# A change to a kernel

A Trainium2 kernel in Tile. Each change is traced through the code before it is run; then its result is given, and at the end why.

## The kernel

This version passes the check below.

~~~python
from contextlib import ExitStack
from itertools import chain
import concourse.bass as bass
import concourse.tile as tile
from concourse import mybir
from concourse._compat import with_exitstack
from concourse.bass import ds, ts
from concourse.masks import make_identity
F32 = mybir.dt.float32
BF16 = mybir.dt.bfloat16
AF = mybir.ActivationFunctionType
ALU = mybir.AluOpType
AX = mybir.AxisListType
PSUM = bass.MemoryType.PSUM
DRAM = bass.MemoryType.DRAM
P = 128
C = 256
KC = C // P
L = 1024
HL = 512
NG = 16
HEADS, DH = 4, 32
INNER = HEADS * DH
NJ = L // P
DI = 512
ND = DI // P
NS = 64
RANK = 16
CONV = 4
TB = 512
NT = L // TB
SLOTS = 16
UNITS = ND * NT * 4 * 8
_COLS = {}
_n = 0
for _name, _w in (
    ("b_out", KC), ("b_ff2", KC), ("g1", KC), ("beta1", KC), ("g2", KC), ("beta2", KC),
    ("b_ff1", 1), ("conv_b", ND), ("dt_b", ND), ("D", ND),
    ("conv_w", ND * CONV), ("rel_h", KC * 32), ("rel_w", KC * 32), ("A_log", ND * NS),
):
    _COLS[_name] = (_n, _w)
    _n += _w
NV = _n
@with_exitstack
def attention_then_scan_kernel(
    ctx: ExitStack,
    tc: tile.TileContext,
    x: bass.AP,
    pos: bass.AP,
    w_qk: bass.AP,
    w_v: bass.AP,
    w_out: bass.AP,
    w_ff1: bass.AP,
    w_ff2: bass.AP,
    w_gate: bass.AP,
    w_in: bass.AP,
    w_x: bass.AP,
    w_dt: bass.AP,
    w_o: bass.AP,
    gate_bias: bass.AP,
    vecs: bass.AP,
    out: bass.AP,
):
    nc = tc.nc
    B = x.shape[0]
    def pool(name, bufs, **kw):
        return ctx.enter_context(tc.tile_pool(name=name, bufs=bufs, **kw))
    const = pool("const", 1)
    wts = pool("wts", 1)
    wide = pool("wide", 9)
    half = pool("half", 4)
    ptp = pool("ptp", 4)
    small = pool("small", 2)
    dutp = pool("dutp", 6)
    blk = pool("blk", 2)
    hst = pool("hst", 1)
    dram = pool("dram", 2, space=DRAM)
    dram1 = pool("dram1", 1, space=DRAM)
    aps = pool("aps", 4, space=PSUM)
    yps = pool("yps", 1, space=PSUM)
    accp = pool("accp", 1, space=PSUM)
    mm = pool("mm", 2, space=PSUM)
    def psum(name, dims=P):
        return mm.tile([P, HL], F32, name=name, tag="mm")[:dims]
    def work(name, n=L):
        return wide.tile([P, L + 2 + CONV], F32, name=name, tag="wide")[:, :n]
    def hwork(name):
        return half.tile([P, HL], F32, name=name, tag="half")
    def hs(h):
        return ts(h, HL)
    vec = const.tile([P, NV], F32, name="vec")
    nc.sync.dma_start(vec, vecs)
    def col(name, i=0, n=1):
        o, w = _COLS[name]
        assert i + n <= w
        return vec[:, o + i : o + i + n]
    gate_b = const.tile([1, C], F32, name="gate_b")
    nc.sync.dma_start(gate_b, gate_bias)
    one_row = const.tile([1, P], F32, name="one_row")
    nc.vector.memset(one_row, 1.0)
    ident = const.tile([P, P], F32, name="ident")
    make_identity(nc, ident)
    avg = const.tile([P, P], F32, name="avg")
    nc.vector.memset(avg, 1.0 / C)
    eps = const.tile([P, 1], F32, name="eps")
    nc.vector.memset(eps, 1e-5)
    cwh = const.tile([P, ND * CONV], F32, name="cwh")
    nc.vector.tensor_scalar(cwh, col("conv_w", 0, ND * CONV), 0.5, None, ALU.mult)
    cbh = const.tile([P, ND], F32, name="cbh")
    nc.vector.tensor_scalar(cbh, col("conv_b", 0, ND), 0.5, None, ALU.mult)
    a_neg = work("a_neg", ND * NS)
    nc.scalar.activation(a_neg, col("A_log", 0, ND * NS), AF.Exp)
    nc.vector.tensor_scalar(a_neg, a_neg, -1.0, None, ALU.mult)
    acol = const.tile([P, DI // 2], F32, name="acol")
    a2 = work("a2", 2 * P).rearrange("p (j n i) -> p j n i", j=2, i=2)
    for k in range(ND):
        ps = psum("acol_ps")[:, :64].rearrange("p (q s) -> p q s", q=4)
        nc.vector.memset(a2, 0.0)
        for j in range(2):
            nc.vector.tensor_copy(a2[:, j, :, j], a_neg[:, ts(k, NS)])
        for j in range(2):
            nc.tensor.matmul(
                ps, a2[:, j].rearrange("p n i -> p (n i)"),
                ident.rearrange("p (q j s) -> p q j s", q=4, j=2)[:, :, j],
                start=(j == 0), stop=(j == 1),
            )
        nc.scalar.copy(acol[:, ts(k, 64)].rearrange("p (q s) -> p q s", q=4), ps)
    pick = const.tile([P, 8, NS, 2], BF16, name="pick")
    for e in range(2):
        some = ident[ds(64 * e, 48), ds(64 * e, 48)].rearrange("p (r j i) -> p r i j", r=3, j=2)
        one = work("one", 16).rearrange("p (i j) -> p i j", j=2)[ds(64 * e, 48)]
        nc.vector.tensor_tensor(one, some[:, 0], some[:, 1], ALU.add)
        nc.vector.tensor_tensor(one, one, some[:, 2], ALU.add)
        nc.vector.tensor_copy(
            pick[ds(64 * e, 48)], one.unsqueeze(2).to_broadcast([48, 8, NS, 2])
        )
    par = const.tile([P, 2], F32, name="par")
    for j in range(2):
        nc.vector.tensor_reduce(par[:, j : j + 1], ident[:, j:P:2], AX.X, ALU.add)
    turn = const.tile([P, 4, 2, 64], F32, name="turn")
    nc.vector.memset(turn, 0.0)
    grid = ident.rearrange("p (m r) -> p m r", r=8)
    for e in range(4):
        for j in range(2):
            v = turn[:, e, j].rearrange("p (m e) -> p m e", e=4)[:, :, e]
            nc.vector.tensor_copy(v, grid[:, :, 2 * e + j])
    dsel = const.tile([P, ND, 2, 32], F32, name="dsel")
    nc.vector.memset(dsel, 0.0)
    one = work("one", 32).rearrange("p (j s) -> p j s", j=2)
    nc.vector.tensor_reduce(
        one, ident.rearrange("p (q j s) -> p j s q", q=4, j=2), AX.X, ALU.add
    )
    for k in range(ND):
        nc.vector.tensor_scalar(dsel[:, k, :, :16], one, col("D", k), None, ALU.mult)
    ones = dram1.tile([1, L], F32, name="ones", tag="ones")
    t = work("ones_s")[:1]
    nc.vector.memset(t, 1.0)
    nc.sync.dma_start(ones, t)
    rel = dram1.tile([C, L], F32, name="rel", tag="rel")
    for k in range(KC):
        t = work("rel_s").rearrange("p (i j) -> p i j", j=32)
        rh = col("rel_h", 32 * k, 32).unsqueeze(1).to_broadcast([P, 32, 32])
        rw = col("rel_w", 32 * k, 32).unsqueeze(2).to_broadcast([P, 32, 32])
        nc.vector.tensor_copy(t, rh)
        nc.vector.tensor_tensor(t, t, rw, ALU.add)
        nc.sync.dma_start(rel[ts(k, P), :], t)
    def weights(*specs):
        w = wts.tile([P, 4672], F32, name="w", tag="w")
        at, views = 0, []
        for src, k in specs:
            n = src.shape[-1]
            if k == 0:
                v = w[: src.shape[0], at : at + n]
                nc.sync.dma_start(v, src)
                at += n
            else:
                v = w[:, at : at + k * n].rearrange("p (k e) -> p k e", k=k)
                nc.sync.dma_start(v, src.rearrange("(k p) e -> p k e", p=P))
                at += k * n
            views.append(v)
        return views
    def grouped(ap):
        return ap.rearrange("p (h g t) -> p h g t", g=NG, t=2)
    def over_group(s):
        return s.unsqueeze(1).unsqueeze(3).to_broadcast([P, L // (2 * NG), NG, 2])
    def group_norm(src, dst):
        def sum_of(part, s, k):
            view = part.rearrange("p (h g t) -> p g h t", g=NG, t=2)
            nc.vector.tensor_reduce(s[:, k, :], view, AX.XY, ALU.add)
        def mean_of(s, name):
            m = psum(f"{name}_ps")[:, :NG]
            for k in range(KC):
                nc.tensor.matmul(m, avg, s[:, k, :], start=(k == 0), stop=(k == KC - 1))
            return m
        per = C / (C * L / NG)
        s = small.tile([P, KC, NG], F32, name="gn_s", tag="gn_s")
        sum_of(src[0], s, 0)
        yield 1.2
        sum_of(src[1], s, 1)
        m = mean_of(s, "gn_m")
        yield 1.2
        s = small.tile([P, KC, NG], F32, name="gn_q", tag="gn_s")
        qs = []
        nc.vector.tensor_scalar(m, m, per, None, ALU.mult)
        for k in range(KC):
            nc.vector.tensor_tensor(grouped(dst[k]), grouped(src[k]), over_group(m), ALU.subtract)
            q = work("gn_sq")
            nc.scalar.activation(q, dst[k], AF.Square)
            qs.append(q)
            yield 1.2
        sum_of(qs[0], s, 0)
        yield 1.2
        sum_of(qs[1], s, 1)
        del qs, q
        v = mean_of(s, "gn_v")
        yield 1.2
        nc.scalar.activation(v, v, AF.Ln, bias=eps, scale=per)
        nc.scalar.activation(v, v, AF.Exp, scale=-0.5)
        yield 1.5
        for k in range(KC):
            nc.vector.tensor_tensor(grouped(dst[k]), grouped(dst[k]), over_group(v), ALU.mult)
            yield 1.2
    def layer_norm(src, dst, g, b):
        def mean_of(parts, name):
            m = psum(name)
            for k in range(KC):
                nc.tensor.matmul(m, avg, parts[k], start=(k == 0), stop=(k == KC - 1))
            return m
        def centre(h, m):
            qs = []
            for k in range(KC):
                d = dst[k][:, hs(h)]
                nc.vector.tensor_tensor(d, src[k][:, hs(h)], m, ALU.subtract)
                q = hwork("ln_sq")
                nc.scalar.activation(q, d, AF.Square)
                qs.append(q)
            return qs
        m = mean_of([t[:, hs(0)] for t in src], "ln_m")
        yield 1
        q0 = centre(0, m)
        m = mean_of([t[:, hs(1)] for t in src], "ln_m")
        yield 1.2
        q1 = centre(1, m)
        vs = [mean_of(q0, "ln_v")]
        yield 1.2
        vs.append(mean_of(q1, "ln_v"))
        yield 1
        for v in vs:
            nc.scalar.activation(v, v, AF.Ln, bias=eps)
        for v in vs:
            nc.scalar.activation(v, v, AF.Exp, scale=-0.5)
        yield 2
        for h in range(2):
            for k in range(KC):
                d = dst[k][:, hs(h)]
                nc.vector.tensor_tensor(d, d, vs[h], ALU.mult)
                nc.scalar.activation(d, d, AF.Identity, bias=col(b, k), scale=col(g, k))
            yield 1.2
    state = [dict() for _ in range(B)]
    def load_x(b, src):
        xs = []
        for k in range(KC):
            t = work("xs")
            nc.sync.dma_start(t, src[ts(k, P), :])
            xs.append(t)
        return xs
    def store(dst, tiles):
        for k, t in enumerate(tiles):
            nc.sync.dma_start(dst[ts(k, P), :], t)
    def attention_layer(b):
        wqk_s, wv_s, wout_s, wff1_s, wff2_s = weights(
            (w_qk, KC), (w_v, KC), (w_out, 1), (w_ff1, KC), (w_ff2, 1)
        )
        xs = load_x(b, x[b])
        tok = load_x(b, pos)
        yield 1
        gn = [work("gn") for _ in range(KC)]
        yield from group_norm(xs, gn)
        for k in range(KC):
            nc.vector.tensor_tensor(tok[k], tok[k], gn[k], ALU.add)
            yield 1.4
        kept = dram.tile([C, L], F32, name="kept", tag="kept")
        store(kept, tok)
        xn = [work("xn") for _ in range(KC)]
        yield from layer_norm(tok, xn, "g1", "beta1")
        vv = []
        for g in range(2):
            t = work("vv").rearrange("p (j h e) -> p j h e", j=NJ // 2, h=HEADS)
            nc.vector.memset(t[:, :, :, DH:], 1.0)
            ps = psum("v_ps").rearrange("p (j e) -> p j e", j=NJ // 2)
            for j in range(NJ // 2):
                for k in range(KC):
                    nc.tensor.matmul(
                        ps[:, j, :], xn[k][:, ts(g * (NJ // 2) + j, P)], wv_s[:, k, :],
                        start=(k == 0), stop=(k == KC - 1),
                    )
            nc.scalar.copy(t[:, :, :, :DH], ps.rearrange("p j (h d) -> p j h d", h=HEADS))
            vv.append(t)
            yield 1
        def query_key(pair):
            qa, ka = work("qa"), work("ka")
            for e in range(2):
                nc.sync.dma_start(ka[2 * DH * e + DH : 2 * DH * e + DH + 1], ones)
            for hf in range(2):
                ps = psum("qk_ps")
                for k in range(KC):
                    nc.tensor.matmul(
                        ps, wqk_s[:, k, ts(pair, P)], xn[k][:, hs(hf)],
                        start=(k == 0), stop=(k == KC - 1),
                    )
                for e in range(2):
                    o = 2 * DH * e
                    nc.scalar.activation(
                        qa[o : o + DH, hs(hf)], ps[o : o + DH], AF.Copy, scale=DH**-0.5
                    )
                    nc.scalar.copy(ka[o : o + DH, hs(hf)], ps[o + DH : o + 2 * DH])
                    yield 1
            return qa, ka
        ao = sums = None
        av = None
        def evacuate(pair, hf, e):
            h, o = 2 * pair + e, 2 * DH * e
            nc.scalar.copy(ao[ts(h, DH), hs(hf)], av[o : o + DH])
            nc.scalar.copy(sums[ts(h, DH), hs(hf)], av[o + DH : o + 2 * DH])
        for pair in range(HEADS // 2):
            qa, ka = yield from query_key(pair)
            mx = small.tile([P, 2, NJ, 2], F32, name="mx", tag="mx")
            waiting = []
            def maxima():
                for s, e, c, hf in waiting:
                    nc.vector.tensor_reduce(mx[:, e, c, hf : hf + 1], s, AX.X, ALU.max)
                waiting.clear()
            for c in range(NJ):
                for hf in range(2):
                    maxima()
                    for e in range(2):
                        r = ds(2 * DH * e, DH)
                        s = psum("s_ps")
                        nc.tensor.matmul(s, qa[r, ts(c, P)], ka[r, hs(hf)], start=True, stop=True)
                        waiting.append((s, e, c, hf))
                    yield 1.2
            maxima()
            neg = small.tile([P, 2, NJ], F32, name="neg", tag="neg")
            nc.vector.tensor_reduce(neg, mx, AX.X, ALU.max, negate=True)
            for e in range(2):
                o = 2 * DH * e + DH
                for hf in range(2):
                    row = psum("row_ps", 1)
                    for c in range(NJ // 2):
                        i = hf * (NJ // 2) + c
                        nc.tensor.matmul(
                            row[:, ts(c, P)], neg[:, e, i : i + 1], ident, start=True, stop=True
                        )
                    nc.scalar.copy(qa[o : o + 1, hs(hf)], row)
                yield 1.2
            if pair == 0:
                ao, sums = work("ao"), work("sums")
            for hf in range(2):
                pts = []
                def values(j):
                    for e in range(2):
                        nc.tensor.matmul(
                            av[ts(e, 2 * DH)],
                            vv[j // (NJ // 2)][:, j % (NJ // 2), 2 * pair + e, :], pts[e],
                            start=(j == 0), stop=(j == NJ - 1),
                        )
                    pts.clear()
                for j in range(NJ):
                    if j == 1:
                        av = accp.tile([P, HL], F32, name="av", tag="av")
                    if pts:
                        values(j - 1)
                    for e in range(2):
                        r = ds(2 * DH * e, DH + 1)
                        s = psum("st_ps")
                        nc.tensor.matmul(s, ka[r, ts(j, P)], qa[r, hs(hf)], start=True, stop=True)
                        pt = ptp.tile([P, HL], F32, name="pt", tag="pt")
                        nc.scalar.activation(pt, s, AF.Exp)
                        pts.append(pt)
                    if j == 0 and hf == 1:
                        evacuate(pair, 0, 1)
                    yield 1.2
                values(NJ - 1)
                evacuate(pair, hf, 0)
                yield 1
            evacuate(pair, 1, 1)
            yield 1
        den = dram.tile([2, HEADS, L], F32, name="den", tag="den")
        nc.sync.dma_start(den[0], sums[::DH, :])
        few = small.tile([P, HEADS * L // P], F32, name="few", tag="few")
        rows = [den[i].rearrange("h (p c) -> (h p) c", c=HEADS * L // P) for i in range(2)]
        nc.sync.dma_start(few, rows[0])
        tok = load_x(b, kept)
        yield 1
        yield 1
        nc.vector.reciprocal(few, few)
        yield 0.5
        nc.sync.dma_start(rows[1], few)
        for h in range(HEADS):
            nc.sync.dma_start(sums[ts(h, DH)], den[1, h : h + 1].partition_broadcast(DH))
        yield 1
        yield 1
        yield 1
        outs = []
        for hf in range(2):
            nc.vector.tensor_tensor(ao[:, hs(hf)], ao[:, hs(hf)], sums[:, hs(hf)], ALU.mult)
            for k in range(KC):
                for i, ps in outs:
                    if i == k:
                        t = tok[k][:, hs(0)]
                        nc.vector.scalar_tensor_tensor(t, ps, col("b_out", k), t, ALU.add, ALU.add)
            outs.clear()
            for k in range(KC):
                ps = psum("o_ps")
                nc.tensor.matmul(ps, wout_s[:, 0, ts(k, P)], ao[:, hs(hf)], start=True, stop=True)
                outs.append((k, ps))
            yield 1.5
        for k, ps in outs:
            t = tok[k][:, hs(1)]
            nc.vector.scalar_tensor_tensor(t, ps, col("b_out", k), t, ALU.add, ALU.add)
        del outs, ps
        yield 1.2
        xs = load_x(b, x[b])
        xn = [work("xn2") for _ in range(KC)]
        yield from layer_norm(tok, xn, "g2", "beta2")
        hdn = work("hdn")
        f1 = []
        for hf in range(2):
            nc.vector.tensor_tensor(xs[hf], xs[hf], tok[hf], ALU.add)
            ps = psum("f1_ps")
            for k in range(KC):
                nc.tensor.matmul(
                    ps, wff1_s[:, k, :], xn[k][:, hs(hf)], start=(k == 0), stop=(k == KC - 1)
                )
            f1.append(ps)
            yield 1.5
        for hf in range(2):
            nc.scalar.activation(hdn[:, hs(hf)], f1[hf], AF.Gelu, bias=col("b_ff1"))
        yield 2
        outs = []
        for hf in range(3):
            for k, ps in enumerate(outs):
                t = xs[k][:, hs(hf - 1)]
                nc.vector.scalar_tensor_tensor(t, ps, col("b_ff2", k), t, ALU.add, ALU.add)
            outs = []
            for k in range(KC if hf < 2 else 0):
                ps = psum("f2_ps")
                nc.tensor.matmul(ps, wff2_s[:, 0, ts(k, P)], hdn[:, hs(hf)], start=True, stop=True)
                outs.append(ps)
            yield 1.2
        state[b]["xs"] = xs
        xr = dram.tile([C, L], F32, name="xr", tag="xr")
        state[b]["xr"] = xr
        store(xr, xs)
    def scan_inputs(b):
        st = state[b]
        wx_s, win_s, wdt_s, wg_s = weights(
            (w_x, ND), (w_in, KC), (w_dt, 0), (w_gate.rearrange("c t o -> c (t o)"), KC)
        )
        wg_s = wg_s.rearrange("p k (t o) -> p k t o", t=3)
        xs = st.pop("xs")
        xp = [work("xp", L + 2) for _ in range(KC)]
        body = [t[:, 1 : L + 1] for t in xp]
        for t in xp:
            nc.vector.memset(t[:, 0:1], 0.0)
            nc.vector.memset(t[:, L + 1 : L + 2], 0.0)
        yield from group_norm(xs, body)
        del xs
        rels = load_x(b, rel)
        yield 1
        for k in range(KC):
            nc.vector.tensor_tensor(body[k], body[k], rels[k], ALU.add)
            yield 1.4
        del rels
        zs = dram.tile([DI, L], F32, name="zs", tag="zs")
        ready = []
        def finish_z():
            for d, hf, z, t, ps in ready:
                nc.vector.scalar_tensor_tensor(z[:, hs(hf)], t, 1.0, ps, ALU.add, ALU.mult)
                if hf == 1:
                    nc.sync.dma_start(zs[ts(d, P), :], z)
            ready.clear()
        for d in range(ND):
            z = work("z")
            for hf in range(2):
                finish_z()
                ps = psum("z_ps")
                for k in range(KC):
                    nc.tensor.matmul(
                        ps, win_s[:, k, ds(DI + d * P, P)], body[k][:, hs(hf)],
                        start=(k == 0), stop=(k == KC - 1),
                    )
                t = hwork("z_t")
                nc.scalar.activation(t, ps, AF.Tanh, scale=0.5)
                ready.append((d, hf, z, t, ps))
                yield 1
        del z, t, ps
        us, ups = [], []
        ud = dram.tile([DI, L], F32, name="ud", tag="ud")
        gs = dram.tile([C, L], F32, name="gs", tag="gs")
        def project(d, hf):
            if hf == 0:
                ups.append(work("up", L + CONV - 1))
                nc.vector.memset(ups[d][:, : CONV - 1], 0.0)
                us.append(work("u"))
            ps = psum("u_ps")
            for k in range(KC):
                nc.tensor.matmul(
                    ps, win_s[:, k, ts(d, P)], body[k][:, hs(hf)],
                    start=(k == 0), stop=(k == KC - 1),
                )
            last = d * CONV + CONV - 1
            nc.scalar.copy(ups[d][:, ds(CONV - 1 + hf * HL, HL)], ps)
            nc.scalar.activation(
                us[d][:, hs(hf)], ps, AF.Identity,
                bias=cbh[:, d : d + 1], scale=cwh[:, last : last + 1],
            )
        def tap(d, t):
            i = d * CONV + t
            u = us[d]
            nc.vector.scalar_tensor_tensor(
                u, ups[d][:, t : t + L], cwh[:, i : i + 1], u, ALU.mult, ALU.add
            )
        gates = {}
        def gate(o, hf, q):
            if (hf, q) == (0, 0):
                gates["g"] = work("g")
            if q == 0:
                gates["ps"] = psum("g_ps")
            g, ps = gates["g"], gates["ps"]
            first = o * HL + hf * 2 + q
            for i in range(3 * KC):
                k, t = divmod(i, 3)
                nc.tensor.matmul(
                    ps[:, ts(q, C)], xp[k][:, ds(first + t, P, 4)], wg_s[:, k, t, :],
                    start=(i == 0), stop=False,
                )
            nc.tensor.matmul(ps[:, ts(q, C)], one_row, gate_b, start=False, stop=True)
            if q == 1:
                nc.scalar.activation(g[:, hs(hf)], ps, AF.Tanh, scale=0.5)
                if hf == 1:
                    nc.sync.dma_start(gs[ts(o, P), :], g)
        finish_z()
        project(0, 0)
        yield 1
        project(0, 1)
        yield 1
        for d in range(ND):
            for t in range(2):
                tap(d, t)
                if d + 1 < ND:
                    project(d + 1, t)
                yield 1.6
            tap(d, 2)
            nc.scalar.activation(ups[d][:, :L], us[d], AF.Tanh)
            gate(d // 2, d % 2, 0)
            yield 1.6
            nc.vector.scalar_tensor_tensor(us[d], ups[d][:, :L], 1.0, us[d], ALU.add, ALU.mult)
            ups[d] = None
            nc.sync.dma_start(ud[ts(d, P), :], us[d])
            gate(d // 2, d % 2, 1)
            yield 1.6
        gates.clear()
        del xp, body
        dt, bc = work("dt"), work("bc")
        for hf in range(2):
            for dst, lo, n in ((dt, 0, RANK), (bc, RANK, 2 * NS)):
                ps = psum("x_ps", n)
                for d in range(ND):
                    nc.tensor.matmul(
                        ps, wx_s[:, d, lo : lo + n], us[d][:, hs(hf)],
                        start=(d == 0), stop=(d == ND - 1),
                    )
                nc.scalar.copy(dst[:n, hs(hf)], ps)
                yield 1.2
        rows = dram.tile([2 * NS, L], F32, name="rows", tag="rows")
        nc.sync.dma_start(rows, bc)
        dps = dram.tile([ND * 3 * P, L], BF16, name="dps", tag="dps")
        dus = dram.tile([ND * NT * P, TB], F32, name="dus", tag="dus")
        dpv = dps.rearrange("(k q e p x) t -> k p e q x t", k=ND, q=4, e=2, p=3)
        duv = dus.rearrange("(k t d) c -> k d t c", k=ND, t=NT)
        def begin(d, hf):
            ps = psum("d_ps")
            nc.tensor.matmul(ps, wdt_s[:, ts(d, P)], dt[:RANK, hs(hf)], start=True, stop=True)
            e, s = hwork("sp_e"), hwork("sp_s")
            nc.scalar.activation(e, ps, AF.Abs, bias=col("dt_b", d))
            nc.scalar.activation(e, e, AF.Exp, scale=-1.0)
            nc.scalar.activation(s, e, AF.Copy, bias=1.0)
            nc.scalar.activation(ps, ps, AF.Relu, bias=col("dt_b", d))
            return ps, e, s
        def rest(ps, e, s):
            nc.vector.scalar_tensor_tensor(ps, s, 1.0, ps, ALU.subtract, ALU.subtract)
            nc.vector.tensor_tensor(ps, ps, e, ALU.subtract)
        items = [begin(0, 0)]
        yield 1.2
        for d in range(ND):
            items.append(begin(d, 1))
            rest(*items[0])
            yield 1.5
            rest(*items[1])
            for ps, e, s in items:
                nc.scalar.activation(s, s, AF.Ln)
            yield 1.7
            pc = [ptp.tile([P, L], BF16, name="pc", tag="pt") for _ in range(3)]
            for hf, (ps, e, s) in enumerate(items):
                nc.vector.tensor_tensor(ps, s, ps, ALU.subtract)
                nc.scalar.copy(pc[0][:, hs(hf)], ps)
            yield 1.4
            du = work("du")
            for hf, (ps, e, s) in enumerate(items):
                nc.vector.tensor_tensor(du[:, hs(hf)], us[d][:, hs(hf)], ps, ALU.mult)
            nc.sync.dma_start(duv[d], du.rearrange("d (t c) -> d t c", t=NT))
            yield 1.4
            for hf, (ps, e, s) in enumerate(items):
                nc.vector.tensor_tensor(ps, ps, pc[0][:, hs(hf)], ALU.subtract)
                nc.scalar.copy(pc[1][:, hs(hf)], ps)
            yield 1.4
            for hf, (ps, e, s) in enumerate(items):
                nc.vector.tensor_tensor(pc[2][:, hs(hf)], ps, pc[1][:, hs(hf)], ALU.subtract)
            items, ps, e, s = [], None, None, None
            for p in range(3):
                for e in range(2):
                    nc.sync.dma_start(dpv[d, p, e], pc[p][e:P:2])
            if d + 1 < ND:
                items = [begin(d + 1, 0)]
            yield 1.4
        st.update(zs=zs, gs=gs, ud=ud, rows=rows, dps=dps, dus=dus)
        st["ys"] = dram.tile([DI, L], F32, name="ys", tag="ys")
        yield 1
    GATE = 17.0
    def gate_and_store(b):
        st = state[b]
        (wo_s,) = weights((w_o, ND))
        ys, zs = [], []
        for src, dst in (("ys", ys), ("zs", zs)):
            for d in range(ND):
                t = work("y")
                nc.sync.dma_start(t, st[src][ts(d, P), :])
                dst.append(t)
        yield 1
        yield 1
        for d in range(ND):
            nc.vector.tensor_tensor(ys[d], ys[d], zs[d], ALU.mult)
            yield 1.3
        del zs, t
        gs, xs = load_x(b, st["gs"]), load_x(b, st["xr"])
        ready = []
        def finish():
            for o, hf, ps in ready:
                nc.vector.scalar_tensor_tensor(ps, gs[o][:, hs(hf)], 1.0, ps, ALU.add, ALU.mult)
                t = xs[o][:, hs(hf)]
                nc.vector.scalar_tensor_tensor(t, ps, 0.25, t, ALU.mult, ALU.add)
                if hf == 1:
                    nc.sync.dma_start(out[b, ts(o, P), :], xs[o])
            ready.clear()
        for o in range(KC):
            for hf in range(2):
                ps = psum("m_ps")
                for q in range(2):
                    first = o * HL + hf * 2 + q
                    for d in range(ND):
                        nc.tensor.matmul(
                            ps[:, ts(q, C)], ys[d][:, ds(first, P, 4)], wo_s[:, d, :],
                            start=(d == 0), stop=(d == ND - 1),
                        )
                    if q == 0:
                        finish()
                    yield 1.1
                ready.append((o, hf, ps))
        finish()
        yield 1
        st.clear()
    units = [
        (b, t, k, q, i)
        for b in range(B) for t in range(NT) for k in range(ND) for q in range(4) for i in range(8)
    ]
    blocks, loaded, decays = {}, {}, {}
    now = {}
    def load(n):
        b, t, k, q, i = units[n]
        st = state[b]
        if (k, q, i) == (0, 0, 0):
            bt = blk.tile([P, TB], F32, name="bt", tag="bt")
            ct = blk.tile([P, TB], F32, name="ct", tag="ct")
            for v, lo in ((bt, 0), (ct, NS)):
                src = st["rows"][lo : lo + NS, ts(t, TB)]
                nc.sync.dma_start(v, src.unsqueeze(1).to_broadcast([NS, 2, TB]))
            blocks[b, t] = {"bt": bt, "ct": ct}
        if i == 0:
            pieces = blk.tile([P, TB], BF16, name="pieces", tag="pieces")
            for e in range(2):
                src = st["dps"][ds(((k * 4 + q) * 2 + e) * 48, 48), ts(t, TB)]
                nc.sync.dma_start(pieces[ds(64 * e, 48)], src)
            blocks[b, t, k, q] = pieces
        if (q, i) == (0, 4):
            u = blk.tile([P, TB], F32, name="u_y", tag="u_y")
            nc.sync.dma_start(u, st["ud"][ts(k, P), ts(t, TB)])
            blocks[b, t, k] = u
        du = dutp.tile([P, 2, TB], F32, name="dub", tag="dub")
        src = st["dus"][ts(k * NT + t, P)].rearrange(
            "(q j i e) c -> q i j (e c)", q=4, j=2, i=8
        )[q, i]
        nc.sync.dma_start(
            du.rearrange("p e c -> p (e c)"),
            src.unsqueeze(0).to_broadcast([NS, 2, 2 * TB]),
        )
        loaded[n] = du
    def inputs(n):
        b, t = units[n][:2]
        for e in range(2):
            v = loaded[n][:, e, :]
            nc.gpsimd.tensor_tensor(v, v, blocks[b, t]["bt"], ALU.mult)
    def decay(n):
        b, t, k, q, i = units[n]
        pieces = blocks[b, t, k, q]
        decays[n] = [aps.tile([P, TB], F32, name="a", tag="a") for _ in range(2)]
        for e, a in enumerate(decays[n]):
            r = ds(64 * e, 48)
            w = pick[r, i].rearrange("p n j -> p (n j)")
            nc.tensor.matmul(a, w, pieces[r], start=True, stop=True)
        for e, a in enumerate(decays[n]):
            at = 64 * k + 16 * q + 2 * i + e
            nc.scalar.activation(a, a, AF.Exp, scale=acol[:, at : at + 1])
    def scan(n, e):
        b, t, k, q, i = units[n]
        if (i, e) == (0, 0):
            if (t, k, q) == (0, 0, 0):
                now["last"] = blk.tile([P, DI // 2], F32, name="last", tag="last")
            now["h", q % 2] = hst.tile([P, SLOTS, TB], F32, name=f"h{q % 2}", tag=f"h{q % 2}")
        at = 64 * k + 16 * q + 2 * i + e
        first = now["last"][:, at : at + 1] if t else 0.0
        nc.vector.tensor_tensor_scan(
            now["h", q % 2][:, 2 * i + e, :], decays[n][e], loaded[n][:, e, :], first,
            ALU.mult, ALU.add,
        )
        if e == 1:
            del decays[n], loaded[n]
    def spread_c(b, t):
        if t == 0:
            now["cd"] = hst.tile([P, TB // 16, P], F32, name="cd", tag="cd")
            nc.gpsimd.memset(now["cd"], 0.0)
        ct = blocks[b, t]["ct"].rearrange("p (a c e) -> p a c e", c=4, e=4)
        for c in range(4):
            for j in range(2):
                nc.scalar.activation(
                    now["cd"][:, :, 40 * c + j : 40 * c + j + 7 : 2], ct[:, :, c],
                    AF.Identity, scale=par[:, j : j + 1],
                )
    def outputs(b, t, k, q):
        if q == 0:
            now["yb"] = yps.tile([P, HL], F32, name="yb", tag="yb")
        cd, yb, hbuf = now["cd"], now["yb"], now["h", q % 2]
        u = blocks[b, t, k]
        own, rows = ds(256, 256), ds(32 * q, 32)
        if t == 0:
            nc.scalar.copy(now["last"][:, ds(64 * k + 16 * q, 16)], hbuf[:, :, TB - 1])
        for half in range(2):
            for s in range(4):
                for c in range(4):
                    for g in range(4):
                        at = 256 * half + 64 * s + 16 * g + 4 * c
                        nc.tensor.matmul(
                            yb[ts(g, 32), ts(s, 64)],
                            cd[:, at // 16, ts(c, 32)], hbuf[:, :, at : at + 4],
                            start=(c == 0), stop=(c == 3),
                        )
                if s % 2 == 0:
                    yield
            y2 = blk.tile([P, 256], F32, name="y2", tag="y2")
            nc.scalar.copy(y2, yb[:, :256])
            yield
            for s in range(4):
                cols = ds(256 + 64 * s, 64)
                for j in range(2):
                    nc.tensor.matmul(
                        yb[ts(j, 32), cols], dsel[rows, k, j],
                        u[rows, ds(256 * half + 64 * s, 64)], start=True, stop=False,
                    )
                for e in range(4):
                    for j in range(2):
                        nc.tensor.matmul(
                            yb[32 * j : 32 * j + 16, cols],
                            y2[:, 64 * s + e : 64 * s + 64 : 4], turn[:, e, j],
                            start=False, stop=(e == 3),
                        )
            yo = blk.tile([64, 256], F32, name="yo", tag="yo")
            nc.scalar.copy(yo, yb[:64, own])
            for j in range(2):
                nc.sync.dma_start(
                    state[b]["ys"][ds(k * P + 32 * q + 16 * j, 16), ds(t * TB + 256 * half, 256)],
                    yo[32 * j : 32 * j + 16],
                )
            if half == 0:
                yield
        if q == 3:
            del blocks[b, t, k]
    def prepare(b):
        return chain(attention_layer(b), scan_inputs(b))
    steps = sum(prepare(0))
    AHEAD, START = 5, 8
    for n in range(AHEAD):
        load(n)
    for n in range(2):
        inputs(n)
        decay(n)
    running = []
    side, rate, due = iter(()), 0.0, 0.0
    for n, (b, t, k, q, i) in enumerate(units):
        at = n % UNITS
        if at == 0:
            parts, total = [], 0
            if b > 0:
                parts.append(gate_and_store(b - 1))
                total += GATE
            if b + 1 < B:
                parts.append(prepare(b + 1))
                total += steps
            side = chain(*parts)
            rate, due = total / (UNITS - AHEAD - START - 2), 0.0
        if at == UNITS - AHEAD:
            for _ in side:
                pass
        if n + AHEAD < len(units):
            load(n + AHEAD)
        if n + 2 < len(units):
            inputs(n + 2)
        scan(n, 0)
        if at >= START:
            due += rate
            while due > 0.0:
                due -= next(side, 1e9)
        scan(n, 1)
        if n + 2 < len(units):
            decay(n + 2)
        for g in list(running):
            if next(g, g) is g:
                running.remove(g)
        if i == 0 and n > 0:
            g = outputs(*units[n - 1][:4])
            next(g)
            running.append(g)
        if (k, q, i) == (0, 0, 6):
            spread_c(b, t)
    for g in running:
        for _ in g:
            pass
    for _ in outputs(*units[-1][:4]):
        pass
    for _ in gate_and_store(B - 1):
        pass
    last = {}
    order = mybir.DependencyInfo(mybir.DependencyClass.NoSync, mybir.DependencyReason.DATA)
    queues = (
        mybir.EngineType.PE, mybir.EngineType.Activation,
        mybir.EngineType.DVE, mybir.EngineType.Pool,
    )
    for ins in list(nc.cur_bb.bb.instructions):
        if ins.engine in queues:
            if ins.engine in last:
                tc.add_manual_dep(ins, last[ins.engine], order, reason="program order")
            last[ins.engine] = ins.name
def kernel(**inputs):
    import numpy as np
    import concourse.bacc as bacc
    from concourse.bass_utils import run_bass_kernel_spmd
    a0 = {k[8:]: np.asarray(v) for k, v in inputs.items() if k.startswith("L0_conv_")}
    a1 = {k[8:]: np.asarray(v) for k, v in inputs.items() if k.startswith("L1_conv_")}
    x = np.asarray(inputs["x"])
    B = x.shape[0]
    def by_part(v, k):
        return v.reshape(k, P, -1).transpose(1, 0, 2).reshape(P, -1)
    qkv = a0["w_qkv"].reshape(C, 3, HEADS, DH)
    parts = {
        "b_out": by_part(a0["b_out"], KC), "b_ff2": by_part(a0["b_ff2"], KC),
        "g1": by_part(a0["g1"], KC), "beta1": by_part(a0["beta1"], KC),
        "g2": by_part(a0["g2"], KC), "beta2": by_part(a0["beta2"], KC),
        "b_ff1": by_part(a0["b_ff1"], 1),
        "conv_b": by_part(a1["conv_b"], ND), "dt_b": by_part(a1["dt_proj_b"], ND),
        "D": by_part(a1["D"], ND), "conv_w": by_part(a1["conv_w"], ND),
        "rel_h": by_part(a1["rel_h"], KC), "rel_w": by_part(a1["rel_w"], KC),
        "A_log": by_part(a1["A_log"], ND),
    }
    arrays = {
        "x": x.reshape(B, C, L),
        "pos": a0["pos_embedding"][0].T,
        "w_qk": qkv[:, :2].transpose(0, 2, 1, 3).reshape(C, 2 * INNER),
        "w_v": qkv[:, 2].reshape(C, INNER),
        "w_out": a0["w_out"],
        "w_ff1": a0["w_ff1"],
        "w_ff2": a0["w_ff2"],
        "w_gate": a1["gate_w"].transpose(1, 2, 0),
        "w_in": a1["in_proj_w"].T,
        "w_x": a1["x_proj_w"].T,
        "w_dt": a1["dt_proj_w"].T,
        "w_o": a1["out_proj_w"].T,
        "gate_bias": a1["gate_b"][None],
        "vecs": np.concatenate([parts[n] for n in _COLS], axis=1),
    }
    arrays = {f"in_{k}_dram": np.ascontiguousarray(v) for k, v in arrays.items()}
    nc = bacc.Bacc("TRN2", target_bir_lowering=False, num_devices=1)
    args = [
        nc.dram_tensor(k, v.shape, mybir.dt.from_np(v.dtype), kind="ExternalInput").ap()
        for k, v in arrays.items()
    ]
    args.append(nc.dram_tensor("out_0_dram", (B, C, L), F32, kind="ExternalOutput").ap())
    with tile.TileContext(nc) as tc:
        attention_then_scan_kernel(tc, *args)
    r = run_bass_kernel_spmd(nc, [arrays], core_ids=[0])
    return r.results[0]["out_0_dram"].reshape(x.shape)
~~~

## The check

Each version is built for the chip and then run in the instruction-level simulator with its race detector on. The run must end, and the outputs must be finite and agree with the reference within bounds. A version can fail by a data race, a semaphore race, a deadlock, NaN or inf, wrong values, a read of memory that it has not written, or a refusal by the build. The simulator fills memory that was never written with NaN and refuses most reads of bytes that still belong to an earlier tile. Tile gives a tile its slot at its first write; tiles of one tag take their slots in the order in which the code first writes them, while other ready work may be reordered; a deadlock over slots is found when the kernel is built.

## Change 1, to the kernel above

~~~diff
--- before.py
+++ after.py
@@ -137,21 +137,10 @@
     par = const.tile([P, 2], F32, name="par")
     for j in range(2):
         nc.vector.tensor_reduce(par[:, j : j + 1], ident[:, j:P:2], AX.X, ALU.add)
-    turn = const.tile([P, 4, 2, 64], F32, name="turn")
-    nc.vector.memset(turn, 0.0)
-    grid = ident.rearrange("p (m r) -> p m r", r=8)
+    turn = const.tile([P, 4, 2, 16], F32, name="turn")
+    grid = ident.rearrange("p (m e j) -> p e j m", e=4, j=2)
     for e in range(4):
-        for j in range(2):
-            v = turn[:, e, j].rearrange("p (m e) -> p m e", e=4)[:, :, e]
-            nc.vector.tensor_copy(v, grid[:, :, 2 * e + j])
-    dsel = const.tile([P, ND, 2, 32], F32, name="dsel")
-    nc.vector.memset(dsel, 0.0)
-    one = work("one", 32).rearrange("p (j s) -> p j s", j=2)
-    nc.vector.tensor_reduce(
-        one, ident.rearrange("p (q j s) -> p j s q", q=4, j=2), AX.X, ALU.add
-    )
-    for k in range(ND):
-        nc.vector.tensor_scalar(dsel[:, k, :, :16], one, col("D", k), None, ALU.mult)
+        nc.vector.tensor_copy(turn[:, e], grid[:, e])
     ones = dram1.tile([1, L], F32, name="ones", tag="ones")
     t = work("ones_s")[:1]
     nc.vector.memset(t, 1.0)
@@ -627,22 +616,27 @@
         st.update(zs=zs, gs=gs, ud=ud, rows=rows, dps=dps, dus=dus)
         st["ys"] = dram.tile([DI, L], F32, name="ys", tag="ys")
         yield 1
-    GATE = 17.0
+    GATE = 22.6
     def gate_and_store(b):
         st = state[b]
         (wo_s,) = weights((w_o, ND))
-        ys, zs = [], []
-        for src, dst in (("ys", ys), ("zs", zs)):
-            for d in range(ND):
-                t = work("y")
-                nc.sync.dma_start(t, st[src][ts(d, P), :])
-                dst.append(t)
+        def channels(name, d):
+            t = work("y")
+            nc.sync.dma_start(t, st[name][ts(d, P), :])
+            return t
+        ys = [channels("ys", d) for d in range(ND)]
+        uz = [(channels("ud", d), channels("zs", d)) for d in range(2)]
         yield 1
         yield 1
         for d in range(ND):
-            nc.vector.tensor_tensor(ys[d], ys[d], zs[d], ALU.mult)
-            yield 1.3
-        del zs, t
+            u, z = uz[d]
+            nc.vector.scalar_tensor_tensor(ys[d], u, col("D", d), ys[d], ALU.mult, ALU.add)
+            yield 1.4
+            nc.vector.tensor_tensor(ys[d], ys[d], z, ALU.mult)
+            if d + 2 < ND:
+                uz.append((channels("ud", d + 2), channels("zs", d + 2)))
+            yield 1.4
+        del uz, u, z
         gs, xs = load_x(b, st["gs"]), load_x(b, st["xr"])
         ready = []
         def finish():
@@ -692,10 +686,6 @@
                 src = st["dps"][ds(((k * 4 + q) * 2 + e) * 48, 48), ts(t, TB)]
                 nc.sync.dma_start(pieces[ds(64 * e, 48)], src)
             blocks[b, t, k, q] = pieces
-        if (q, i) == (0, 4):
-            u = blk.tile([P, TB], F32, name="u_y", tag="u_y")
-            nc.sync.dma_start(u, st["ud"][ts(k, P), ts(t, TB)])
-            blocks[b, t, k] = u
         du = dutp.tile([P, 2, TB], F32, name="dub", tag="dub")
         src = st["dus"][ts(k * NT + t, P)].rearrange(
             "(q j i e) c -> q i j (e c)", q=4, j=2, i=8
@@ -714,8 +704,8 @@
         b, t, k, q, i = units[n]
         pieces = blocks[b, t, k, q]
         decays[n] = [aps.tile([P, TB], F32, name="a", tag="a") for _ in range(2)]
-        for e, a in enumerate(decays[n]):
-            r = ds(64 * e, 48)
+        for e in (1, 0):
+            a, r = decays[n][e], ds(64 * e, 48)
             w = pick[r, i].rearrange("p n j -> p (n j)")
             nc.tensor.matmul(a, w, pieces[r], start=True, stop=True)
         for e, a in enumerate(decays[n]):
@@ -747,11 +737,11 @@
                     AF.Identity, scale=par[:, j : j + 1],
                 )
     def outputs(b, t, k, q):
-        if q == 0:
+        if (k, q) == (0, 0):
             now["yb"] = yps.tile([P, HL], F32, name="yb", tag="yb")
+            nc.vector.memset(now["yb"][:, 256:], 0.0)
         cd, yb, hbuf = now["cd"], now["yb"], now["h", q % 2]
-        u = blocks[b, t, k]
-        own, rows = ds(256, 256), ds(32 * q, 32)
+        out4 = yb[:, 256:].rearrange("p (a j m e) -> p a e j m", a=2, j=2, e=4)
         if t == 0:
             nc.scalar.copy(now["last"][:, ds(64 * k + 16 * q, 16)], hbuf[:, :, TB - 1])
         for half in range(2):
@@ -769,31 +759,27 @@
             y2 = blk.tile([P, 256], F32, name="y2", tag="y2")
             nc.scalar.copy(y2, yb[:, :256])
             yield
-            for s in range(4):
-                cols = ds(256 + 64 * s, 64)
-                for j in range(2):
+            for e in range(4):
+                for s in range(4):
                     nc.tensor.matmul(
-                        yb[ts(j, 32), cols], dsel[rows, k, j],
-                        u[rows, ds(256 * half + 64 * s, 64)], start=True, stop=False,
+                        out4[32 * s : 32 * s + 16, half, e],
+                        y2[:, 64 * s + e : 64 * s + 64 : 4], turn[:, e],
+                        start=True, stop=True,
                     )
-                for e in range(4):
-                    for j in range(2):
-                        nc.tensor.matmul(
-                            yb[32 * j : 32 * j + 16, cols],
-                            y2[:, 64 * s + e : 64 * s + 64 : 4], turn[:, e, j],
-                            start=False, stop=(e == 3),
-                        )
-            yo = blk.tile([64, 256], F32, name="yo", tag="yo")
-            nc.scalar.copy(yo, yb[:64, own])
+            if half == 0:
+                yield
+        yo = blk.tile([P, 256], F32, name="yo", tag="yo")
+        nc.scalar.copy(yo, yb[:, 256:])
+        yield
+        to = state[b]["ys"][ds(k * P + 32 * q, 32), ts(t, TB)].rearrange(
+            "(j i) (a s c) -> s j i a c", j=2, a=2, s=4
+        )
+        for s in range(4):
             for j in range(2):
                 nc.sync.dma_start(
-                    state[b]["ys"][ds(k * P + 32 * q + 16 * j, 16), ds(t * TB + 256 * half, 256)],
-                    yo[32 * j : 32 * j + 16],
+                    to[s, j],
+                    yo[32 * s : 32 * s + 16].rearrange("p (a j c) -> p j a c", a=2, j=2)[:, j],
                 )
-            if half == 0:
-                yield
-        if q == 3:
-            del blocks[b, t, k]
     def prepare(b):
         return chain(attention_layer(b), scan_inputs(b))
     steps = sum(prepare(0))
~~~

### Trace

1. Hunks in order.
- Setup: `turn` shrinks to [P,4,2,16]. `dsel` and its `one` are removed.
- `gate_and_store`: `GATE` is 22.6. `ys` takes four "wide" tiles, `uz` holds (ud, zs) pairs, and D*u is added on VectorE.
- `load`: the `u_y` tile (tag in `blk`) goes.
- `decay`: the matmuls run in order e=1, 0.
- `outputs` head: `yb` (one PSUM bank) is made per (b,t), and its columns 256.. are memset. `out4` is a view of them.
- `outputs` tail: 16 transposing matmuls per half, one `yo` [P,256] copy for both halves, an added `yield`, then eight DMAs into `ys`.

2. `turn`. `ident` viewed as "p (m e j) -> p e j m" with e=4, j=2 gives m=16, so `grid[:, e]` is [128,2,16], equal to `turn[:, e]`. All four e are written, so dropping the memset leaves no hole. The value is ident[p, 8m+2e+j], the same selector as before without the zero columns.

3. Are the transposes still right? `out4` splits 256 columns as a=2, j=2, m=16, e=4. For fixed (half, e) the output is 16 partitions x [2,16] with inner step 4. The stationary operand `y2[:, 64*s+e : 64*s+64 : 4]` has 16 columns. The result at partition 32s+i', column 128a+64j+4m+e, is y2[8m+2e+j, 64s+4i'+e]. The old code put that value at row 32j+i', column 64s+4m+e. Row 8m+2e+j of `y2` holds time 4m+e of the 64-wide piece, since cd row 8c+2e+j in group g gives m=4g+c. Correct.

4. Start flags. Does `start=True` on e=1 destroy e=0? The Trainium skill's PSUM page says that the first-matmul flag clears written bits over the bank and quadrant, not the data. Each (half, e) has its own columns and adds nothing later, so the cleared bits do not matter. The groups in `yb[:, :256]` have all closed at c=3 before `y2` is copied. The next half's groups start afresh at c=0.

5. `nc.scalar.copy(yo, yb[:, 256:])` reads all 128 partitions, but matmuls write only 16 of each 32. The others come from `nc.vector.memset(now["yb"][:, 256:], 0.0)`, an fp32 write to PSUM and legal. The tile lives through the 16 blocks of one (b,t), so the zeros stay. The next `yb` is made at i==0 after the `running` loop, and the single `yps` slot's old readers are already traced.

6. Stores. `to` is "(j i) (a s c) -> s j i a c": `to[s, j]` is [16,2,64]. The source is [16,2,64] with column 128a+64j+c. They match, and the dropped partitions are never stored. `yo` per partition is 1 KiB as before.

7. `decay`. Both `a` tiles are still written before their Exp. The first write of tile 1 precedes tile 0, and both slots come free with scan(n-2, ...), traced before `decay`. No cycle.

8. "wide" slots in `gate_and_store`. `ys` 4 plus `uz` 4 is 8 of 9. The pair for d=2 is loaded after u0 and z0 have been read. `uz` still names the old tiles: does that hold slots? In `attention_layer` the names `xs`, `tok`, `gn`, `xn`, `vv` all stay bound, which is 10 tiles against 9 slots in a version that passes, so a Python name does not hold a slot. After u0/z0: ys 4 + u1,z1 + u2,z2 = 8. Later `gs`, `xs` and `ys` make 8. It fits.

9. D*u. `scalar_tensor_tensor(ys[d], u, col("D", d), ys[d], mult, add)` gives u*D+ys, with `ud` rows d*P..; previously the same `ud` data went through `dsel`. All operands are SBUF and start at partition 0. Legal, same value.

10. Yield count of `outputs`. Old: half 0 has s=0, s=2, after y2, end of half = 4; half 1 has s=0, s=2, after y2 = 3; total 7, with the last DMAs after the seventh. New: 4 + 3, then the `yo` copy and one more `yield` = 8, with all eight DMAs after the eighth.

11. Run it by unit for a middle block. At i=0 `next(g)` reaches yield 1, and the generator joins `running` after that loop has run. i=1 reaches yield 2, ..., i=6 yield 7, i=7 yield 8. The next unit with i=0 resumes it in the `running` loop and the DMAs are traced, just before the new generator starts. Within one b this is harmless, as nothing reads `ys` there.

12. Does it stay harmless at the change of b? Take n=256 (UNITS = 4*2*4*8 = 256), b=1, at=0. `outputs(0,1,3,3)` starts, yield 1. at=1: 2. at=2: y2, 3. at=3: transposes, 4. at=4: 5. at=5: 6. at=6: y2, 7. at=7: transposes and `yo` copy, 8. at=8: the DMAs are due in the `running` loop.

13. The reader. At at=0 `side` is `chain(gate_and_store(0), ...)`, and it is stepped from `if at >= START`, START=8. At at=8 `due += rate` is positive, so `next(side)` runs between `scan(n, 0)` and `scan(n, 1)`, ahead of the `running` loop of that unit. That first step executes `ys = [channels("ys", d) for d in range(ND)]`, whose d=3 DMA reads `ys` rows 384..511, all 1024 columns.

14. Rows 480..511 (k=3, q=3), columns 512..1023 (t=1) are written only by the eight DMAs of step 12, traced afterwards. Tile orders accesses as traced: the load comes first and the stores wait behind it as write-after-read. With the old count the last DMAs were traced at at=7, one unit earlier. The new yield removed exactly that margin.

15. What do those bytes hold? For b=0 the `ys` DRAM tile is the first of its tag, and the 32x512 corner has no earlier writer. The load reads never-written memory, filled with NaN. The order is fixed by the trace, so this is not a race and happens on every schedule.

16. Does it need B>1? With B=1, `running` is drained before the final `gate_and_store(B - 1)` and the order is right. The value of B is not printed, but the per-b pipeline with `prepare(b + 1)` is built for several.

17. Weighing. Shapes, PSUM flags, slots and the D term close. The certain fault for B of 2 or more is the load of `ys` before its last block is stored. The root is a read of unwritten DRAM bytes, with NaN as its consequence if the simulator lets the load itself through. The forecast is a read of memory never written, with NaN as the alternative label.

Verdict before the run: it reads memory that it has not written, or goes out of bounds (chance of passing: 6 in 100).

### Result

The version produced NaN or inf.

~~~text
NonfiniteError: ys_1459 has 16384 nan elements, 12.5%
~~~

## Trying a fix

Steps 12 to 15 found this: 16384 is 32 x 512, the unwritten corner of `ys`, and 12.5% of one 128 x 1024 load. The first `side` step must follow the unit that traces those stores. Raising `START` supplies that and keeps the added `yield`.

~~~diff
--- before.py
+++ after.py
@@ -784,5 +784,5 @@
         return chain(attention_layer(b), scan_inputs(b))
     steps = sum(prepare(0))
-    AHEAD, START = 5, 8
+    AHEAD, START = 5, 9
     for n in range(AHEAD):
         load(n)
~~~

The last block of a batch item traces its eight stores at `at` = 8, and `side` now first runs at `at` = 9, so the `ys` loads wait for the stores. `rate` divides by 240 in place of 241, and the drain at `UNITS - AHEAD` is unchanged. The interleaving shifts by a unit, with the same slot orders. The remaining risk is a wrong value in the new `out4` layout or the D term, which the NaN hid; both check out by index. Chance of passing: 91 in 100.

The patched version passed the check.

The run confirms that the order is cured and that the NaN hid no second fault which the check can see; the patched version was not run on a chip. "The first `side` step must follow the unit" is too strong: it has to follow the stores, and a place after the `running` loop of the same unit would do. The patch gives up one unit over which `side` is spread. Dropping a `yield` in `outputs` is another place to mend.

## Why change 1 failed

Tile orders a DRAM load and a store of the same bytes as they are traced, so a store traced later waits behind the load and cannot feed it. Before the change the seventh yield was the last, which put the closing stores at `at` = 7, one unit ahead of the first `next(side)`. Nothing else protected the load. A chip would be harmed too, since the load would take whatever bytes stood in DRAM.

The trace in hindsight. The cause was forecast rightly, but step 17 put the unwritten read first and NaN second, while the check reported NaN. Steps 10 to 14 decided it, and they hold. Step 16 left the size of B open; the result settles that `gate_and_store(0)` ran inside the unit loop, so B is at least 2. The places closed in steps 2 to 9 are unchanged in the patched version, which passes.

To carry over. When a change adds or moves a `yield` in a generator that is interleaved with others, count the unit in which its last store is traced, and compare it with the first unit in which the reader of those bytes may be stepped, including the order inside that unit.
